# A change to a kernel

A Trainium2 kernel in raw Bass. Each change is traced through the code before it is run; then its result is given, and at the end why.

## The inputs

From the reference program:

~~~python
kernel_name = 'mk_flamingo_gated_d1_seqx_r4_439fe1'
~~~

The reference program's inputs, by name, type and shape:

~~~text
x: float32 [8, 256, 512]
ctx_2048: float32 [8, 256, 512]
g_xattn: float32 [1]
g_ffn: float32 [1]
L0_xattn_Wq: float32 [1024, 512]
L0_xattn_Wk: float32 [512, 128]
L0_xattn_Wv: float32 [512, 128]
L0_xattn_Wsk: float32 [512, 128]
L0_xattn_Wsv: float32 [512, 128]
L0_xattn_Wo: float32 [512, 512]
L0_ffn_w_router: float32 [512, 128]
L0_ffn_w_gate: float32 [512, 2048]
L0_ffn_w_up: float32 [512, 2048]
L0_ffn_w_down: float32 [256, 512]
L0_ffn_amplitudes: float32 [128, 8, 2]
L0_ffn_expert_scale: float32 [128]
L0_ffn_shared_w_gate: float32 [512, 512]
L0_ffn_shared_w_up: float32 [512, 512]
L0_ffn_shared_w_down: float32 [512, 512]
~~~

## The kernel

This version passes the check below. Parts that the changes do not touch are left out, as marked.

~~~python
from contextlib import ExitStack
import numpy as np
import concourse.bass as bass
from concourse import mybir
ALU = mybir.AluOpType
ACT = mybir.ActivationFunctionType
AX = mybir.AxisListType
F32 = mybir.dt.float32
F32R = mybir.dt.float32r
P = 128
B, T, HID = 8, 256, 512
H, HK = 32, 8
G = H // HK
# ... lines 14 to 16 left out
HQ = W // 2
HC = HID // P
TB = T // P
# ... lines 20 to 32 left out
NG = 4
# ... lines 34 to 57 left out
SPILLED = B - 4
LAG = 18
# ... lines 60 to 68 stand in the diff
EARLY_STATS = (11, 13)
# ... lines 70 to 85 stand in the diff
    b, rest = divmod(n - offset, UNITS)
    return b if rest == 0 and first <= b < B else None
def queries_due(n, r, part, after=0):
    if n == EARLY_Q[r][part] + after:
        return 1
    return due(n, Q_PROJ[r][part] + after, 2)
def stats_due(n, t):
    return 2 if n == EARLY_STATS[t] else due(n, STATS[t], 3)
# ... lines 94 to 103 left out
def x1_roots_slot(b):
    return wo_slots(b, 1)[-1] + (3 if b < B - 1 else 2)
# ... lines 106 to 112 stand in the diff
def batch_at(n, slot, first=0):
    found = [b for b in range(first, B) if b * UNITS + slot(b) == n]
    return found[0] if found else None
TILES_S = [(0, 0), (0, 1), (1, 0), (1, 1), (0, 2), (1, 2), (0, 3), (1, 3)] + [(n, t) for n in (2, 3) for t in range(4)]
ROUTED, ROUTER_PIECES = NG - 1, 6
LOAD_ROUTER, SPLIT_ROUTER, LAST_ROUTER = -12, (-6, -5), 34
ROUTER_AT = {s: divmod(i, ROUTER_PIECES) for i, s in enumerate((0, 3, 4, 5, 6, 7, 9, 11, 12, 13, 14, 15, 16, 17, 19, 20, 21, 22))}
ROUTED_AT = {max(s for s in ROUTER_AT if ROUTER_AT[s][0] == q) + 1: q for q in range(ROUTED)}
# ... lines 121 to 130 left out
def projections():
    order = [("k", 0, 0), ("v", 0, 0)] + [("q", 0, r) for r in range(G)] + [("k", 1, 0), ("q", 1, 0), ("q", 1, 1)]
    for n in range(SLOTS):
        jobs = [("k", due(n, K_PROJ[0], 2), 0)] + [("q", queries_due(n, i, 0), i) for i in range(G)]
        jobs += [("v", due(n, V_PROJ[0], 1), 0)]
        jobs += [("wo", batch_at(n, lambda b: wo_slots(b, t)[0]), t) for t in range(TB)]
        order += [job for job in jobs if job[1] is not None]
    return {job: n for n, job in enumerate(order)}
def turns():
# ... lines 140 to 153 stand in the diff
    base = -(-nc.sbuf_base // 64) * 64
    KIB = 1024
# ... lines 156 to 162 left out
    def little(name, shape, dt=F32):
        n = int(np.prod(shape[1:])) * 4
# ... lines 165 to 168 left out
    AT = {h: at(f"actT_{h}", (48 + n * 8) * KIB, [P, 2 * HC, T], F32R) for n, h in enumerate(("hi", "lo"))}
# ... lines 170 to 174 left out
    XN = at("xn_rows", 144 * KIB, [P, TB, HID])
# ... lines 176 to 186 left out
    X1 = at("x1_rows", 201 * KIB, [P, TB, HID])
    X1N = at("x1_normal", 208 * KIB, [P, TB, HID])
    XQ = at("row_quarters", 212 * KIB, [P, 4, TB, P])
# ... lines 190 to 253 left out
    ctx_first, ctx_in, x_in, x1_in = sem("ctx_first"), sem("ctx_in"), sem("x_in"), sem("x1_in")
# ... lines 255 to 259 left out
    stats_done, rstd_done, xn_done = sem("stats_done"), sem("rstd_done"), sem("xn_done")
    prep_t, prep_hi = sem("prep_t"), sem("prep_hi")
    q_mm, k_mm, v_mm, q_hi, k_hi = sem("q_mm"), sem("k_mm"), sem("v_mm"), sem("q_hi"), sem("k_hi")
    pj_done, turn_done = sem("pj_done"), sem("turn_done")
# ... lines 264 to 271 left out
    oT_hi, oT_lo, wo_mm, x1_ag, x1_rt, x1_n = (
        sem("oT_hi"), sem("oT_lo"), sem("wo_mm"), sem("x1_ag"), sem("x1_rt"), sem("x1_n"))
    xT_mm, xT_hi, x1_kept, xT_kept = sem("xT_mm"), sem("xT_hi"), sem("x1_kept"), sem("xT_kept")
    xT_in = [sem(f"xT_in{q}") for q in range(SPILLED // 2)]
    quarters_in, quarters_out, x_split = sem("quarters_in"), sem("quarters_out"), sem("x_split")
# ... lines 277 to 291 left out
    c_in = [sem("c_in0"), sem("c_in1")]
# ... lines 293 to 299 stand in the diff
    kv_d = [a[f"L0_xattn_{n}"].rearrange("(c p) n -> p c n", p=P) for n in ("Wsk", "Wk", "Wsv", "Wv")]
# ... lines 301 to 327 left out
    JOBS, TURNS, MOVES = projections(), turns(), moves()
# ... lines 329 to 332 left out
    def place(*job):
        return FIRST_BANKS[job] if job in FIRST_BANKS else PJ[:, JOBS[job] % 2, :]
    def turn_place(*job):
        kind, b, t = job
        if job == LAST_TURN:
            return PJ[:, len(JOBS) % 2, :]
        if kind == "prep" and b < 2 and t == 1:
            return (PJ[:, 0, :], FIRST_BANKS["k", 0, 0])[b]
        return PT_
    def passed(*job):
# ... lines 343 to 350 stand in the diff
        return slice(None), slice(HC, 2 * HC), slice(t * P, (t + 1) * P)
# ... lines 352 to 366 left out
    def chunks(v):
        return v.rearrange("p (c n) -> p c n", c=HC)
    def xT_place(h, b, t):
        if b < SPILLED:
            return XS[h][:, :, t * P:(t + 1) * P] if h == "hi" else XS[h][:, t]
        return XT[h][:, b, :, t * P:(t + 1) * P]
    def kept_loads(q):
        return 32 * min(2, SPILLED - 2 * q)
# ... lines 375 to 395 left out
    PART_JOBS = {job: n + 1 for n, job in enumerate(
# ... lines 397 to 412 left out
    def quarter(n, row, col):
        return raw[:, (EXPERT + n) % 2, col, row * HH * P:(row + 1) * HH * P]
    def w_source(n, w):
        return {B11: quarter(n, 0, 0), B21: quarter(n, 1, 0), B22: quarter(n, 1, 1)}.get(w, TS[:, max(w - T1, 0), :])
# ... lines 417 to 422 left out
    def _(sp):
        sp.dma_start(CTX[ctx_half(0)], ctx_t[:, 0, 0:HH]).then_inc(ctx_first, 16)
        sp.dma_start(CTX[ctx_half(1)], ctx_t[:, 0, HH:HC]).then_inc(ctx_in, 16)
        def weight(n):
# ... lines 427 to 430 left out
            if len(src.shape) == 3:
# ... lines 432 to 441 stand in the diff
            sp.dma_start(CTX[:], ctx_t[:, b]).then_inc(ctx_in, 16)
        def keep_k(b):
            if b == 0:
                sp.wait_ge(k_hi, 1)
            for j, (_, part) in enumerate(PASSES):
                if b > 0 or part == "lo":
                    sp.wait_ge(pj_done, passed("k", b, 0))
                sp.dma_start(k_kept_d[b % 2, :, j], K[part][:].rearrange("p j w s -> p (j w s)").bitcast(F32)
                             ).then_inc(k_kept, 16)
        def keep_q(b):
            sp.wait_ge(pj_done, passed("q", b, G - 1))
# ... lines 453 to 469 left out
        def stack_q_first(g):
            sp.wait_ge(pj_done, passed("q", 0, G - 1))
            wait_rows(sp, g)
            stack_q_direct(0, g, stack_in[g])
        def stack_q(b, g):
            sp.wait_ge(st_mm, (b - 1) * UNITS + NB * (g + 1))
            if straight(b):
                sp.wait_ge(pj_done, passed("q", b, G - 1))
                stack_q_direct(b, g, q_in[g])
                return
# ... lines 480 to 490 stand in the diff
            for dst, src in zip(raw_places(idx), (first, second)):
                sp.dma_start(dst.rearrange("p (c n) -> p c n", c=src.shape[1]), src).then_inc(raw_in[idx % 2], 16)
        def load_shared(n):
            load(SHARED + n, cols(a["L0_ffn_shared_w_gate"], n), cols(a["L0_ffn_shared_w_up"], n))
# ... lines 495 to 503 stand in the diff
        for n in range(FIRST_O, len(halves)):
# ... lines 505 to 511 left out
        for n in range(SLOTS):
# ... lines 513 to 518 left out
            b = due(n, KEEP_K, 2)
# ... lines 520 to 524 left out
            for g in range(HK):
                b = due(n, STACKED[g], 1)
                if b is not None:
                    stack_k(b, g)
                    stack_q(b, g)
            b = due(n, LOAD_ROWS, 3)
# ... lines 531 to 540 stand in the diff
                    sp.wait_ge(x1_n, TB * b)
                    sp.wait_ge(x1_kept, 16 * TB * b)
                else:
                    sp.wait_ge(prep_t, 2 * TB)
                sp.dma_start(X1[:], x_t[:, b]).then_inc(x1_in, 16)
            for t in range(TB):
                b = batch_at(n, lambda b: wo_slots(b, t)[-1] + 2)
# ... lines 548 to 557 stand in the diff
                sp.dma_start(xT_kept_d[b, 0].rearrange("p c n -> p (c n)"),
                             XS["hi"][:].rearrange("p c n -> p (c n)").bitcast(F32)).then_inc(xT_kept, 16)
# ... lines 560 to 566 left out
            if s == LOAD_ROUTER:
                sp.wait_ge(turn_done, passed("prep", B - 1, TB - 1))
                router = cols(a["L0_ffn_w_router"], 0)
                load(0, router[:, 0:2], router[:, 2:4])
            if s in XT_AT:
                m, j = XT_AT[s]
                sp.wait_ge(pj_done, passed("v", B - 1, 0) if j else passed("q", B - 1, G - 1))
# ... lines 574 to 591 left out
        for e in range(2):
            load(EXPERT + e, cols(a["L0_ffn_w_gate"], e), cols(a["L0_ffn_w_up"], e))
# ... lines 594 to 637 left out
    def _(pool):
# ... lines 639 to 667 left out
        def ctx_low(b, j):
            pool.wait_ge(ctx_hi, 2 * b + j + 1)
            pool.tensor_tensor(AT["lo"][ctx_half(j)], CTX[ctx_half(j)], AT["hi"][ctx_half(j)].bitcast(F32),
                               ALU.subtract).then_inc(ctx_lo, 1)
# ... lines 672 to 677 left out
        def o_low(p):
            c = p % HC
            pool.wait_ge(oT_hi, p + 1)
            pool.tensor_tensor(OT["lo"][:, :, c, :], OR[p % 2][:].rearrange("p (t n) -> p t n", t=TB),
                               OT["hi"][:, :, c, :].bitcast(F32), ALU.subtract).then_inc(oT_lo, 1)
        def normalise(b):
            for t in range(TB):
                n = b * TB + t
                pool.wait_ge(rstd_done, b + 2)
# ... lines 687 to 694 stand in the diff
                for g in range(HK):
                    pool.wait_ge(q_in[g], q_loads(1))
            if 1 <= b <= SPILLED:
                pool.wait_ge(xT_kept, 48 * b)
# ... lines 699 to 713 stand in the diff
                               ALU.subtract).then_inc(weights_pool, 1)
        def split_lo(idx):
            pool.wait_ge(w_hi, min(idx, EXPERT) * 2 + 2)
            for src, hi, lo in zip(raw_places(idx), split_places("hi", idx), split_places("lo", idx)):
                pool.tensor_tensor(lo, src, hi.bitcast(F32), ALU.subtract).then_inc(w_lo, 1)
        def difference(i):
# ... lines 720 to 722 left out
            link(pool.tensor_tensor(s3, v("a11", "hi"), v("a21", "hi"), ALU.subtract))
            link(pool.tensor_tensor(s3, s3, v("a11", "lo"), ALU.add))
            pool.tensor_tensor(s3, s3, v("a21", "lo"), ALU.subtract).then_inc(s_raw, 1)
            pool.wait_ge(s_raw, 2 * i + 1)
            link(pool.tensor_tensor(s2, v("a22", "hi"), s3, ALU.subtract))
            pool.tensor_tensor(s2, s2, v("a22", "lo"), ALU.add).then_inc(s_raw, 1)
# ... lines 729 to 735 stand in the diff
        pool.memset(half[:], -0.5).then_inc(ones_set, 1)
# ... lines 737 to 744 left out
        for n in range(SLOTS):
            for j in range(2):
                b = due(n, CTX_LOW[j], 2)
# ... lines 748 to 755 left out
            b = batch_at(n, x1_roots_slot)
# ... lines 757 to 763 left out
            for t in range(TB):
                b = batch_at(n, lambda b: x1_roots_slot(b) + (2 * t + 2 if b < B - 1 else 0))
                if b is not None:
                    x1_normalise(b, t)
# ... lines 768 to 777 stand in the diff
            if s == 28:
# ... lines 779 to 784 left out
        def sum_low(name, i):
# ... lines 786 to 788 left out
            pool.tensor_tensor(operand(name, "lo", c, g), two(R[SLOT[name, i]][:]), operand(name, "hi", c, g).bitcast(F32),
                               ALU.subtract).then_inc(s_lo, 1)
# ... lines 791 to 801 left out
        def sum4(i):
# ... lines 803 to 806 left out
            link(pool.tensor_tensor(dst, v("a12", "hi"), v("s2", "hi"), ALU.subtract))
            link(pool.tensor_tensor(dst, dst, v("a12", "lo"), ALU.add))
            pool.tensor_tensor(dst, dst, v("s2", "lo"), ALU.subtract).then_inc(s4_raw, 1)
        def weight_sums(n):
# ... lines 811 to 819 left out
            pool.tensor_tensor(t4, quarter(n, 1, 0), t2, ALU.subtract).then_inc(t_sums, 1)
        def weight_low(n, ws):
            for w in ws:
                pool.wait_ge(e_hi, 7 * n + W_ORDER.index(w) + 1)
                pool.tensor_tensor(WS[n % 2]["lo"][:, w, :], w_source(n, w), WS[n % 2]["hi"][:, w, :].bitcast(F32),
                                   ALU.subtract).then_inc(e_lo, 1)
# ... lines 826 to 840 left out
        pool.wait_ge(turn_done, len(TURNS))
# ... lines 842 to 867 left out
        for u in range(UNITS_E):
# ... lines 869 to 873 left out
            elif g == 0:
# ... lines 875 to 879 left out
    def _(act):
        def weights_high(n):
            act.wait_ge(stage_in[n % 8], 16 * (n // 8 + 1))
            act.activation(halves[n][1]["hi"], staged(n), ACT.Copy).then_inc(weights_hi, 1)
        def rows_out(g):
            if g == 0:
                act.wait_ge(consts_in, 48)
            act.activation(KS[:, g].rearrange("p i v w s -> p i (v w) s"),
                           key_rows[:].rearrange("p v w -> p (v w)").unsqueeze(1).unsqueeze(3).broadcast_to(
                               [P, NB, 2 * W, 2]),
                           ACT.Copy).then_inc(rows_act, 1)
            for r in range(G):
                act.activation(QS[:, g, :, :, r, :],
                               onehot[:].rearrange("p (f w) -> p f w", f=2).unsqueeze(1).broadcast_to([P, NB, 2, HQ]),
                               ACT.Copy, scale=slopes[:, g, r:r + 1]).then_inc(rows_act, 1)
# ... lines 895 to 899 left out
        def ctx_high(b, j):
            if b == 0:
                act.wait_ge((ctx_first, ctx_in)[j], 16)
            else:
                act.wait_ge(ctx_in, 16 * (b + 1))
# ... lines 905 to 916 stand in the diff
                act.wait_ge(k_kept, 16 * PARTS * b)
            act.activation(K["hi"][:].rearrange("p j w s -> p s (j w)"),
                           place("k", b, 0).rearrange("p (s n) -> p s n", s=2), ACT.Copy).then_inc(k_hi, 1)
        def q_high(b, r):
            if b == 2 and r == 0:
                first_stacked(act)
            elif b >= 3 and r == 0:
                act.wait_ge(q_kept, 16 * PARTS * (b - 2))
# ... lines 925 to 930 stand in the diff
        def stack_max(p):
# ... lines 932 to 944 left out
        def o_high(p):
# ... lines 946 to 949 left out
            elif c == 0:
                wait_split(act, len(halves) - 1)
# ... lines 952 to 959 stand in the diff
                act.wait_ge(q_mm, G * B)
# ... lines 961 to 967 stand in the diff
            if used:
                act.wait_ge(*used)
            for src, dst in zip(raw_places(idx), split_places("hi", idx)):
                act.activation(dst, src, ACT.Copy).then_inc(w_hi, 1)
        def logits_high(q):
            act.wait_ge(router_mm, q + 1)
            act.activation(logitsT[q][:], (PJ if q < ROUTED else PG)[:, q % 2, :], ACT.Copy).then_inc(logits_out, 1)
# ... lines 975 to 984 left out
        act.dma_start(chunks(staging(0)), halves[0][0]).then_inc(stage_in[0], 16)
# ... lines 986 to 1021 left out
        for n in range(SLOTS):
            for i in range(2):
                b = due(n, CTX_HIGH[i], 2)
                if b is not None:
                    ctx_high(b, i)
                b = due(n, PREP[i] + 1, 2)
                if b is not None:
                    prep_high(b, i)
            b = due(n, K_PROJ[2] + 1, 2)
# ... lines 1031 to 1036 left out
            for t in range(TB):
                b = batch_at(n, lambda b: x_split_slot(b, t))
                if b is not None:
                    x_high(b, t)
            if LAG <= n < END + LAG:
                exponentials(n - LAG)
# ... lines 1043 to 1048 stand in the diff
            if FIRST_O <= n - SPLIT_WO + FIRST_O < len(halves):
                weights_high(n - SPLIT_WO + FIRST_O)
# ... lines 1051 to 1057 left out
            if s == SPLIT_ROUTER[0]:
                split_hi(0, (xT_kept, 48 * SPILLED))
# ... lines 1060 to 1067 left out
            if n - END == LAST_ROUTER + 1:
                logits_high(ROUTED)
# ... lines 1070 to 1073 left out
        def sum_high(name, i):
# ... lines 1075 to 1078 left out
            act.activation(operand(name, "hi", c, g), two(R[SLOT[name, i]][:]), ACT.Copy).then_inc(s_hi, 1)
        def sum4_high(i):
            c, g = BLOCKS[i]
            act.wait_ge(s4_raw, i + 1)
            act.activation(operand("s4", "hi", c, g), two(TP[:, i // 2, i % 2, :]), ACT.Copy).then_inc(s4_hi, 1)
        def weight_high(n, ws):
            for w in ws:
                if w >= T1:
                    act.wait_ge(t_sums, n + 1)
                act.activation(WS[n % 2]["hi"][:, w, :], w_source(n, w), ACT.Copy).then_inc(e_hi, 1)
        def shared_hi(t):
# ... lines 1090 to 1092 left out
            act.activation(DL["hi"][:, t % 2], at_tile(hT, t), ACT.Copy).then_inc(sd_hi, 1)
# ... lines 1094 to 1113 left out
        def coeff_columns(q):
            act.wait_ge(coeff_t, q + 1)
            act.activation(coeffT[:, group_columns(q)], PC[q % 2], ACT.Copy).then_inc(coeff_out, 1)
        def coeff_rows():
            act.wait_ge(c_mm, 1)
            act.activation(cS, PC[NG % 2], ACT.Copy).then_inc(c_out, 1)
# ... lines 1120 to 1143 left out
        def pair_hi(i):
# ... lines 1145 to 1151 left out
            act.activation(pair_part("hi", i % 2), pair_rows(p), ACT.Copy).then_inc(d_hi, 1)
        def take(u, part, src, j):
            act.wait_ge(part_mm, multiplied(part, u))
            act.activation(TP[:, u % 2, j, :], src[:, u % 2, :], ACT.Copy).then_inc(taken, 1)
# ... lines 1156 to 1197 left out
    def _(dve):
# ... lines 1199 to 1203 left out
        def row_stats(b, t):
            if b == 1:
                dve.wait_ge(x1_in, 16)
            else:
                dve.wait_ge(x_in, 16 * max(b, 1))
# ... lines 1209 to 1211 left out
        def normalise(b, t):
# ... lines 1213 to 1215 left out
            rows = rows_of(b)[:, t, :]
            dve.tensor_scalar(rows, rows, mv[:, n, 0:1], rstd[:, n:n + 1],
                              ALU.subtract, ALU.mult).then_inc(xn_done, 1)
# ... lines 1219 to 1229 left out
        def weights_low(n):
            dve.wait_ge(weights_hi, n + 1)
            dve.tensor_tensor(halves[n][1]["lo"], staged(n), halves[n][1]["hi"].bitcast(F32),
                              ALU.subtract).then_inc(weights_dve, 1)
        def ctx_low(b, j):
            dve.wait_ge(ctx_hi, 2 * b + j + 1)
            dve.tensor_tensor(AT["lo"][ctx_half(j)], CTX[ctx_half(j)], AT["hi"][ctx_half(j)].bitcast(F32),
# ... lines 1237 to 1243 stand in the diff
            dve.tensor_tensor(K["lo"][:].rearrange("p j w s -> p s (j w)"),
                              place("k", b, 0).rearrange("p (s n) -> p s n", s=2),
                              K["hi"][:].bitcast(F32).rearrange("p j w s -> p s (j w)"), ALU.subtract
                              ).then_inc(pj_done, 1)
        def q_low(b, r):
            dve.wait_ge(q_hi, G * b + r + 1)
            dve.tensor_tensor(queries_of(b)["lo"][:, :, :, r, :].rearrange("p i f w -> p (i f) w"),
                              place("q", b, r)[:, 0:T].rearrange("p (c w) -> p c w", w=HQ),
                              queries_of(b)["hi"][:, :, :, r, :].rearrange("p i f w -> p (i f) w").bitcast(F32), ALU.subtract
                              ).then_inc(pj_done, 1)
        def v_out(b):
            dve.wait_ge(v_mm, 2 * (b + 1))
# ... lines 1256 to 1259 left out
        def v_turned_out(b):
# ... lines 1261 to 1263 left out
            dve.tensor_copy(VA[:, :, :, 0:D], turn_place("turn_v", b, 0).rearrange(
                "p (j g d) -> p j g d", j=NB, g=HK)).then_inc(turn_done, 1)
# ... lines 1266 to 1273 left out
        def max_halves(p):
# ... lines 1275 to 1279 left out
            dve.tensor_tensor(NMH[:, p % 2, 1], both, NMH[:, p % 2, 0].bitcast(F32), ALU.subtract).then_inc(nm_lo, 1)
# ... lines 1281 to 1293 left out
        def residual(b, t):
# ... lines 1295 to 1297 left out
            dve.wait_ge(x1_in, 16 * (b + 2))
            dve.wait_ge(wo_mm, n + 1)
            dve.scalar_tensor_tensor(out=X1[:, t, :], in0=place("wo", b, t), scalar=tg[:, 0:1],
                                     in1=X1[:, t, :], op0=ALU.mult, op1=ALU.add).then_inc(pj_done, 1)
        def x1_row_stats(b, t):
            n = b * TB + t
            dve.wait_ge(pj_done, passed("wo", b, t))
            link(dve.bn_stats(x1_stats[:, n, :], X1[:, t, :]))
            dve.bn_aggr(x1_mv[:, n, :], x1_stats[:, n, :]).then_inc(x1_ag, 1)
        def turn_quarters(rows, t, job):
            dve.wait_ge(quarters_in, 64 * (MOVES[job] + 1))
            dve.transpose(turned_tokens(rows[:, t, :]), XQ[:, :, t, :].rearrange("p b (c f) -> p b c f", c=HC)
# ... lines 1310 to 1317 stand in the diff
            return dve.tensor_tensor(dst, up_bank(q), SG[:, q % 2, :], ALU.mult).then_inc(prod_done, 1)
        def logits_rows(q):
            dve.wait_ge(logits_t, q + 1)
            ins = dve.tensor_copy(PR_[:, q * 4:(q + 1) * 4, 0:E], PT_.rearrange("p (t e) -> p t e", e=E))
            if q < ROUTED:
                ins.then_inc(turn_done, 1)
# ... lines 1324 to 1365 left out
        for n in range(SLOTS):
# ... lines 1367 to 1376 left out
            p = pair_due(n, O_BACK)
# ... lines 1378 to 1386 stand in the diff
            b = due(n, K_PROJ[2] + 1, 2)
# ... lines 1388 to 1393 left out
            b = due(n, V_PROJ[2] + 1, 1)
            if b is not None:
                v_out(b)
            b = due(n, TURN_V + 1)
            if b is not None:
                v_turned_out(b)
            for t in range(TB):
                b = batch_at(n, lambda b: wo_slots(b, t)[-1] + 2)
                if b is not None and b < B - 1:
                    x1_row_stats(b, t)
                b = batch_at(n, lambda b: wo_slots(b, t)[-1] + 1)
                if b is not None:
                    residual(b, t)
# ... lines 1407 to 1416 stand in the diff
                if b is not None:
# ... lines 1418 to 1436 left out
        def top_experts(step):
            w = per_tile
            if step == 0:
                dve.wait_ge(turn_done, len(TURNS))
                link(dve.tensor_reduce(w["row_max"][:], probs, AX.X, ALU.max))
            elif step == 1:
                dve.tensor_tensor(probs, probs, over(w["row_max"][:]), ALU.subtract).then_inc(shifted, 1)
            elif step == 4:
# ... lines 1445 to 1447 left out
            elif step == 5:
                link(dve.tensor_tensor(probs, probs, over(w["row_inv"][:]), ALU.mult))
            elif step in (6, 7):
# ... lines 1451 to 1454 left out
            elif step == 8:
# ... lines 1456 to 1469 left out
        def shared_lo(t):
            dve.wait_ge(sd_hi, t + 1)
            dve.tensor_tensor(DL["lo"][:, t % 2], at_tile(hT, t), DL["hi"][:, t % 2].bitcast(F32),
                              ALU.subtract).then_inc(sd_lo, 1)
# ... lines 1474 to 1491 left out
        def sum4_low(i):
# ... lines 1493 to 1496 left out
            dve.tensor_tensor(operand("s4", "lo", c, g), two(TP[:, i // 2, i % 2, :]), operand("s4", "hi", c, g).bitcast(F32),
                              ALU.subtract).then_inc(s4_lo, 1)
# ... lines 1499 to 1545 left out
        def pair_lo(i):
            dve.wait_ge(d_hi, i + 1)
            dve.tensor_tensor(pair_part("lo", i % 2), pair_rows(PAIR_ORDER[i]), pair_part("hi", i % 2).bitcast(F32),
                              ALU.subtract).then_inc(d_lo, 1)
# ... lines 1550 to 1578 left out
    def _(pe):
        def product(out, stat, mov, cs, before=None):
# ... lines 1581 to 1604 left out
        def take_turn(*job):
            kind, b, t = job
            if kind == "prep" and b < 2 and t == 1:
                if b == 1:
                    pe.wait_ge(pj_done, passed("k", 0, 0))
            elif job == LAST_TURN:
                pe.wait_ge(pj_done, passed("wo", B - 1, 0))
            elif TURNS[job] >= 1:
                pe.wait_ge(turn_done, TURNS[job])
            return turn_place(*job)
        def prep(b, t):
            dst = take_turn("prep", b, t)
            if b + t == 0:
                pe.wait_ge(ident_in, 16)
            pe.wait_ge(xn_done, TB * b + t + 1)
            for c in range(HC):
                ins = pe.transpose(dst[:, c * P:(c + 1) * P], rows_of(b)[:, t, c * P:(c + 1) * P], ident[:])
            ins.then_inc(prep_t, 1)
        def keys_values(job, b, src, steps=range(HC * PARTS)):
            dst = place(job, b, 0)
            m = 0 if job == "k" else 2
            if b == 0 and steps[0] == 0:
                wait_split(pe, HALF_K[src] if job == "k" else HALF_V[src])
            for i in steps:
                c, (w, x) = i // PARTS, PASSES[i % PARTS]
                if i == 0 and src == 0 and (job, b) == ("k", 1):
                    pe.wait_ge(turn_done, passed("prep", 0, TB - 1))
# ... lines 1632 to 1635 left out
                elif job == "k" and src == 1 and i == 0:
                    pe.wait_ge(turn_done, passed("prep", b, TB - 1))
                ins = pe.matmul(dst[:, src * T:(src + 1) * T], WKV[w][:, m + src, c, :], AT[x][:, src * HC + c, :],
                                start=i == 0, stop=i == HC * PARTS - 1, skip_group_check=True)
            if i == HC * PARTS - 1 and job == "v":
                ins.then_inc(v_mm, 1)
# ... lines 1642 to 1664 left out
        def turn_v(b):
            dst = take_turn("turn_v", b, 0)
            pe.wait_ge(pj_done, passed("v", b, 0))
# ... lines 1668 to 1707 left out
        def times_v(p):
            b = p // (HK // 2)
            pe.wait_ge(turn_done, passed("turn_v", b, 0))
# ... lines 1711 to 1730 left out
        def banks_back(b):
            if b == B - 2:
                pe.wait_ge(logits_out, ROUTED)
            elif b == B - 1:
                pe.wait_ge(prod_done, IN_PJ)
        def turn_x(b, t):
            dst = take_turn("x", b, t)
            pe.wait_ge(x1_n, TB * b + t + 1)
            for c in range(HC):
                ins = pe.transpose(dst[:, c * P:(c + 1) * P], X1N[:, t, c * P:(c + 1) * P], ident[:])
            ins.then_inc(xT_mm, 1)
# ... lines 1742 to 1745 left out
        def router(q, part, pieces):
            if part == 0:
                if q == 0:
                    pe.wait_ge(w_lo, 2)
                if q < TB:
                    pe.wait_ge(pj_done, passed("wo", B - 3, q))
                if q == 2:
# ... lines 1753 to 1762 stand in the diff
                        pieces)
# ... lines 1764 to 1778 left out
        def up(q, part=None):
            n, t = TILES_S[q]
            if part in (0, None):
                pe.wait_ge(w_lo, 2 * (SHARED + n) + 2)
                if q < TB:
                    pe.wait_ge(pj_done, passed("wo", B - 2, q))
# ... lines 1785 to 1792 left out
        def turn_logits(q):
            pe.wait_ge(logits_out, q + 1)
            if q < ROUTED:
                take_turn("logits", 0, q)
            else:
                pe.wait_ge(turn_done, len(TURNS))
# ... lines 1799 to 1804 left out
        for t in range(TB):
            prep(0, t)
# ... lines 1807 to 1811 left out
        for t in range(TB):
            prep(1, t)
# ... lines 1814 to 1816 left out
        for n in range(SLOTS):
# ... lines 1818 to 1823 left out
            if p is not None:
# ... lines 1825 to 1836 stand in the diff
            for part in range(3):
                b = due(n, K_PROJ[part], 2)
# ... lines 1839 to 1844 left out
                b = due(n, V_PROJ[part], 1)
# ... lines 1846 to 1872 left out
            if n - END == LAST_ROUTER:
                router(ROUTED, 0, 1)
# ... lines 1875 to 1967 left out
def constants():
    w = np.arange(W)
    slope = np.float32(4.0) * np.power(np.float32(2.0), np.float32(-8.0) * np.arange(H, dtype=np.float32) / np.float32(H))
    def top_bits(v):
        m, e = np.frexp(v)
        return np.ldexp(np.trunc(m * 256) / 256, e).astype(np.float32)
# ... lines 1974 to 1976 left out
    onehot, per_head = np.zeros((P, W), np.float32), np.zeros((P, H), np.float32)
    onehot[:W] = np.eye(W)
# ... lines 1979 to 1981 left out
    keys = np.zeros((P, 2, W), np.float32)
    for v in range(2):
        back = W * (1 - v)
        rel = w[None, :] - back - w[:, None]
        keys[:W, v] = np.where((rel <= 0) & (rel > -W), rel, MASKED)
        keys[FINE:FINE + 2, v] = w - back
        keys[TOP:TOP + 2, v] = 1.0
    return {
        "identity": np.eye(P, dtype=np.float32),
# ... lines 1991 to 1994 left out
def kernel(**inputs):
# ... lines 1996 to 1999 left out
    heads = inputs["L0_xattn_Wo"].reshape(HK // 2, 2, G, D, HID)
    inputs["L0_xattn_Wo"] = np.asarray(heads).transpose(0, 2, 1, 3, 4).reshape(HID, HID)
    turned = np.arange(HID).reshape(4, HC, HQ).transpose(1, 0, 2).reshape(HID)
# ... lines 2003 to 2009 stand in the diff
        v = np.ascontiguousarray(v)
# ... lines 2011 to 2015 left out
~~~

## The check

Each version is built for the chip and then run in the instruction-level simulator with its race detector on. The run must end, and the outputs must be finite and agree with the reference within bounds. A version can fail by a data race, a semaphore race, a deadlock, NaN or inf, wrong values, a read of memory that it has not written, or a refusal by the build. The simulator fills memory that was never written with NaN and refuses most reads of bytes that still belong to an earlier tile.

## Change 1, to the kernel above

~~~diff
--- before.py
+++ after.py
@@ -60,9 +60,9 @@
 PAIR = 2 * NB
 MAX_HALVES, NM_TURN, STACK_MAX = PAIR, PAIR + 1, PAIR + 2
 PV, O_TURN, O_BACK, O_HIGH = LAG + PAIR, LAG + PAIR + 1, LAG + PAIR + 3, LAG + PAIR + 4
-LOAD_ROWS, STATS = -66, (-56, -55)
+LOAD_ROWS, STATS = -61, (-51, -50)
 CTX_HIGH, CTX_LOW = (-42, -41), (-36, -36)
-PREP, K_PROJ, V_PROJ = (-39, -37), (-33, -32, -31), (-12, -11, -10)
+PREP, K_PROJ, V_PROJ = (-41, -37), (-33, -32, -31), (-12, -11, -10)
 Q_PROJ = ((-29, -28, -27), (-26, -25, -24), (-21, -20, -18), (-17, -16, -15))
 EARLY_Q = ((-1, -1, 7), (-1, -1, 8), (9, 10, 11), (12, 13, 14))
 PIECES = 8
@@ -70,16 +70,15 @@
 KEEP_K = K_PROJ[2] + 2
 TURN_V, TIMES_WO, LAST_WO = 19, ((56, 57, 59), (60, 61, 62)), ((56,), (59,))
 LATER_WO = ((57, 59, 60), (61, 62, 63))
-LOAD_X1, KEEP_X = 42, 81
+LOAD_X1, KEEP_X = 42, 84
 STACKED = tuple(NB * g + LAG + NB - UNITS for g in range(HK))
 SPLIT_WO = 12
 FIRST_STACK, WARM = 16 * (1 + PARTS), 7
 TANH, LOAD_GATES = 54, 44
 XT_AT = {-13: (0, 0), -12: (1, 0), -11: (2, 0), -9: (0, 1), -8: (1, 1), -5: (2, 1), -4: (3, 0), -1: (3, 1)}
-TURNED_ROWS = ("L0_ffn_w_router", "L0_ffn_w_gate", "L0_ffn_w_up", "L0_ffn_shared_w_gate", "L0_ffn_shared_w_up", "L0_xattn_Wq", "L0_xattn_Wk", "L0_xattn_Wv")
-MOVE_PREP, TURN_PREP = -44, (-39, -38)
-MOVE_X, TURN_X = 71, (76, 77)
-BY_TENSOR = [("x", B - 2), ("x", B - 1)]
+TURNED_ROWS = ("L0_ffn_w_router", "L0_ffn_w_gate", "L0_ffn_w_up", "L0_ffn_shared_w_gate", "L0_ffn_shared_w_up")
+MOVE_X, TURN_X = 71, (78, 79)
+BY_TENSOR = [("x", B - 3), ("x", B - 2), ("x", B - 1)]
 END = B * UNITS
 SLOTS = END + UNITS + 6
 def due(n, offset, first=0):
@@ -106,7 +105,7 @@
 def x_turn_slot(b, t):
     return (62, 63)[t] if b == B - 1 else (87, 91)[t] if b == SPILLED else (73, 77)[t]
 def x_split_slot(b, t):
-    return x_turn_slot(b, t) + 1 if b >= SPILLED and b != SPILLED + 1 else TURN_X[t] + 1
+    return x_turn_slot(b, t) + 1 if b >= SPILLED else TURN_X[t] + 1
 def wo_due(n, t, part):
     found = [b for b in range(B - 1) if b * UNITS + wo_slots(b, t)[part] == n]
     return found[0] if found else None
@@ -140,14 +139,14 @@
     order = [("prep", b, t) for b in range(2) for t in range(TB)]
     for n in range(SLOTS):
         jobs = [("prep", due(n, PREP[t], 2), t) for t in range(TB)] + [("turn_v", due(n, TURN_V), 0)]
-        jobs += [("x", batch_at(n, lambda b: x_turn_slot(b, t), B - 2), t) for t in range(TB)]
+        jobs += [("x", batch_at(n, lambda b: x_turn_slot(b, t), B - 3), t) for t in range(TB)]
         jobs += [("logits", 0 if n - END in LOGITS_AT else None, LOGITS_AT.get(n - END))]
         order += [job for job in jobs if job[1] is not None]
     return {job: n for n, job in enumerate(order)}
 def moves():
     order = []
     for n in range(SLOTS):
-        order += [job for job in (("x", due(n, MOVE_X)), ("prep", due(n, MOVE_PREP, 2))) if job[1] is not None and job not in BY_TENSOR]
+        order += [job for job in (("x", due(n, MOVE_X)),) if job[1] is not None and job not in BY_TENSOR]
     return {job: n for n, job in enumerate(order)}
 def build(nc, a, out):
     ctx = ExitStack()
@@ -293,7 +292,6 @@
     sd_hi, sd_lo, sd_mm, sd_out = sem("sd_hi"), sem("sd_lo"), sem("sd_mm"), sem("sd_out")
     d_hi, d_lo, d_mm, d_out, stored = sem("d_hi"), sem("d_lo"), sem("d_mm"), sem("d_out"), sem("stored")
     x_t = a["x"].rearrange("b (t p) d -> p b t d", p=P)
-    first_t = a["x_first"].rearrange("b (t p) d -> p b t d", p=P)
     ctx_t = a["ctx_2048"].rearrange("b p c n -> p b c n")
     wq_d = a["L0_xattn_Wq"].rearrange("(c p) n -> p c n", p=P)
     wo_d = a["L0_xattn_Wo"].rearrange("(c p) n -> p c n", p=P)
@@ -343,8 +341,6 @@
         return (JOBS[job] if job in JOBS else TURNS[job]) + 1
     def turned_tokens(rows):
         return rows.rearrange("p (c t b) -> p b c t", c=HC, b=4)
-    def turned_rows(b, t):
-        return turn_place("prep", b, t) if b < 2 else XN[:, t, :]
     def rows_of(b):
         return X1 if b == 1 else XN
     def tile_columns(t):
@@ -432,10 +428,7 @@
                 dst = chunks(dst)
             sp.dma_start(dst, src).then_inc(stage_in[n % 8], 16)
         def load_x(b):
-            if b > 2:
-                sp.wait_ge(turn_done, passed("prep", b - 1, TB - 1))
-            else:
-                sp.wait_ge(prep_t, TB)
+            sp.wait_ge(prep_t, TB * b if b > 2 else TB)
             sp.dma_start(XN[:], x_t[:, b]).then_inc(x_in, 16)
         def load_ctx(b):
             sp.wait_ge(ctx_lo, 2 * b)
@@ -480,11 +473,6 @@
             sp.wait_ge(q_kept, 16 * PARTS * (b - 1))
             sp.dma_start(QS[DATA:FINE, g].rearrange("p i f r w -> p (i f r w)").bitcast(F32),
                          q_kept_d[b % 2, g].rearrange("j d n -> (j d) n")).then_inc(q_in[g], 16)
-        def quarters(rows, job):
-            if MOVES[job] >= 1:
-                sp.wait_ge(quarters_out, TB * MOVES[job])
-            for q in range(4):
-                sp.dma_start(XQ[32 * q:32 * (q + 1)], rows[:, :, q * P:(q + 1) * P]).then_inc(quarters_in, 16)
         def load(idx, first, second):
             if 2 <= idx < EXPERT + 2:
                 sp.wait_ge(w_lo, (idx - 1) * 2)
@@ -495,9 +483,9 @@
         for n in range(1, FIRST_O):
             weight(n)
             if n == 2:
-                sp.dma_start(XN[:], first_t[:, 0]).then_inc(x_in, 16)
+                sp.dma_start(XN[:], x_t[:, 0]).then_inc(x_in, 16)
             if n == 9:
-                sp.dma_start(X1[:], first_t[:, 1]).then_inc(x1_in, 16)
+                sp.dma_start(X1[:], x_t[:, 1]).then_inc(x1_in, 16)
         load_ctx(1)
         load_x(2)
         keep_k(0)
@@ -531,10 +519,6 @@
             if b is not None:
                 load_x(b)
                 load_ctx(b)
-            b = due(n, MOVE_PREP, 2)
-            if b is not None:
-                sp.wait_ge(xn_done, TB * (b + 1))
-                quarters(XN, ("prep", b))
             b = due(n, LOAD_X1)
             if b is not None:
                 if b >= 1:
@@ -548,10 +532,6 @@
                 if b is not None:
                     sp.wait_ge(pj_done, passed("wo", b, t))
                     sp.dma_start(x1_kept_d[:, b, t], X1[:, t, :]).then_inc(x1_kept, 16)
-            b = due(n, MOVE_X)
-            if b is not None and b < B - 2:
-                sp.wait_ge(x1_n, TB * (b + 1))
-                quarters(X1N, ("x", b))
             b = due(n, KEEP_X)
             if b is not None and b < SPILLED:
                 sp.wait_ge(x_split, TB * (b + 1))
@@ -687,8 +667,8 @@
                 pool.tensor_scalar(XN[:, t, :], XN[:, t, :], mv[:, n, 0:1], rstd[:, n:n + 1],
                                    ALU.subtract, ALU.mult).then_inc(xn_done, 1)
         def x1_normalise(b, t):
-            if b == B - 1:
-                pool.wait_ge(xT_mm, TB)
+            if b > B - 3:
+                pool.wait_ge(xT_mm, TB * (b - B + 3))
             elif b >= 1:
                 pool.wait_ge(x_split, TB * b)
             elif t == 0:
@@ -699,15 +679,11 @@
             n = b * TB + t
             pool.wait_ge(x1_rt, b + 1)
             dst, src = X1N[:, t, :], X1[:, t, :]
-            if b >= B - 2:
+            if b >= B - 3:
                 dst = dst.rearrange("p (j q f) -> p q j f", j=HC, q=4)
                 src = src.rearrange("p (q j f) -> p q j f", j=HC, q=4)
             pool.tensor_scalar(dst, src, x1_mv[:, n, 0:1], x1_rstd[:, n:n + 1],
                                ALU.subtract, ALU.mult).then_inc(x1_n, 1)
-        def x_low(b, t):
-            pool.wait_ge(xT_hi, TB * b + t + 1)
-            pool.tensor_tensor(xT_place("lo", b, t), chunks(X1N[:, t, :]), xT_place("hi", b, t).bitcast(F32),
-                               ALU.subtract).then_inc(x_split, 1)
         def weights_low(n):
             pool.wait_ge(weights_hi, n + 1)
             pool.tensor_tensor(halves[n][1]["lo"], staged(n), halves[n][1]["hi"].bitcast(F32),
@@ -729,7 +705,7 @@
         def first_difference():
             pool.wait_ge(st_mm, END)
             pool.wait_ge(xT_in[0], kept_loads(0))
-            pool.wait_ge(x_split, TB * (SPILLED + 2))
+            pool.wait_ge(turn_done, passed("x", SPILLED + 1, TB - 1))
             difference(0)
         pool.memset(VA[:, 0], 1.0).then_inc(ones_set, 1)
         pool.memset(VA[:, 1:NB], 1.0).then_inc(ones_set, 1)
@@ -768,10 +744,6 @@
             p = split_due(n)
             if p is not None:
                 o_low(p)
-            for t in range(TB):
-                b = batch_at(n - 1, lambda b: x_split_slot(b, t))
-                if b is not None and b < B - 2:
-                    x_low(b, t)
             s = n - (END - UNITS)
             if s == SPLIT_ROUTER[1]:
                 split_lo(0)
@@ -905,12 +877,8 @@
                 act.wait_ge(v_mm, 2 * b - 1)
             act.activation(AT["hi"][ctx_half(j)], CTX[ctx_half(j)], ACT.Copy).then_inc(ctx_hi, 1)
         def prep_high(b, t):
-            if b < 2:
-                act.wait_ge(prep_t, TB * b + t + 1)
-            else:
-                act.wait_ge(quarters_out, TB * MOVES["prep", b] + t + 1)
-                act.wait_ge(v_mm, 2 * b)
-            act.activation(AT["hi"][tile_columns(t)], chunks(turned_rows(b, t)), ACT.Copy).then_inc(prep_hi, 1)
+            act.wait_ge(prep_t, TB * b + t + 1)
+            act.activation(AT["hi"][tile_columns(t)], chunks(turn_place("prep", b, t)), ACT.Copy).then_inc(prep_hi, 1)
         def k_high(b):
             act.wait_ge(k_mm, b + 1)
             if b >= 1:
@@ -925,6 +893,14 @@
             act.wait_ge(q_mm, G * b + r + 1)
             act.activation(queries_of(b)["hi"][:, :, :, r, :].rearrange("p i f w -> p (i f) w"),
                            place("q", b, r)[:, 0:T].rearrange("p (c w) -> p c w", w=HQ), ACT.Copy).then_inc(q_hi, 1)
+        def quarter(rows, q, job):
+            if q == 0 and MOVES[job] >= 1:
+                act.wait_ge(quarters_out, TB * MOVES[job])
+            if q == 0 and job[0] == "x":
+                act.wait_ge(x1_n, TB * (job[1] + 1))
+            elif q == 0:
+                act.wait_ge(xn_done, TB * (job[1] + 1))
+            act.dma_start(XQ[32 * q:32 * (q + 1)], rows[:, :, q * P:(q + 1) * P]).then_inc(quarters_in, 16)
         def max_out(n):
             act.wait_ge(nm_t, n + 1)
             act.activation(NMT[:, n % 4, :], PM, ACT.Copy).then_inc(nm_out, 1)
@@ -952,8 +928,8 @@
             act.activation(OT["hi"][:, :, c, :], OR[p % 2][:].rearrange("p (t n) -> p t n", t=TB), ACT.Copy
                            ).then_inc(oT_hi, 1)
         def x_high(b, t):
-            if b >= B - 2:
-                act.wait_ge(xT_mm, TB * (b - B + 2) + t + 1)
+            if b >= B - 3:
+                act.wait_ge(xT_mm, TB * (b - B + 3) + t + 1)
             else:
                 act.wait_ge(quarters_out, TB * MOVES["x", b] + t + 1)
             if b == SPILLED and t == 0:
@@ -961,7 +937,7 @@
                 act.wait_ge(v_mm, 2 * B)
             if t == 0 and 1 <= b < SPILLED:
                 act.wait_ge(xT_kept, 48 * b)
-            act.activation(xT_place("hi", b, t), chunks(turn_place("x", b, t) if b >= B - 2 else X1N[:, t, :]), ACT.Copy
+            act.activation(xT_place("hi", b, t), chunks(turn_place("x", b, t) if b >= B - 3 else X1N[:, t, :]), ACT.Copy
                            ).then_inc(xT_hi, 1)
         def split_hi(idx, used=None):
             act.wait_ge(raw_in[idx % 2], (idx - idx % 2) * 16 + 32)
@@ -1043,6 +1019,10 @@
             p = pair_due(n, NM_TURN)
             if p is not None:
                 max_out(p)
+            for q in range(4):
+                b = due(n, MOVE_X + q)
+                if b is not None and b < B - 3:
+                    quarter(X1N, q, ("x", b))
             p = pair_due(n, STACK_MAX)
             if p is not None:
                 stack_max(p)
@@ -1237,7 +1217,7 @@
                               ALU.subtract).then_inc(ctx_lo, 1)
         def prep_low(b, t):
             dve.wait_ge(prep_hi, TB * b + t + 1)
-            dve.tensor_tensor(AT["lo"][tile_columns(t)], chunks(turned_rows(b, t)),
+            dve.tensor_tensor(AT["lo"][tile_columns(t)], chunks(turn_place("prep", b, t)),
                               AT["hi"][tile_columns(t)].bitcast(F32), ALU.subtract).then_inc(turn_done, 1)
         def k_low(b):
             dve.wait_ge(k_hi, b + 1)
@@ -1310,8 +1290,9 @@
                           ).then_inc(quarters_out, 1)
         def x_low(b, t):
             dve.wait_ge(xT_hi, TB * b + t + 1)
-            dve.tensor_tensor(xT_place("lo", b, t), chunks(turn_place("x", b, t)),
-                              xT_place("hi", b, t).bitcast(F32), ALU.subtract).then_inc(turn_done, 1)
+            dve.tensor_tensor(xT_place("lo", b, t), chunks(turn_place("x", b, t) if b >= B - 3 else X1N[:, t, :]),
+                              xT_place("hi", b, t).bitcast(F32), ALU.subtract
+                              ).then_inc(turn_done if b >= B - 3 else x_split, 1)
         def times(q, dst):
             dve.wait_ge(silu_done, q + 1)
             dve.wait_ge(up_mm, q + 1)
@@ -1378,9 +1359,6 @@
             if p is not None:
                 o_back_turn(p)
             for t in range(TB):
-                b = due(n, TURN_PREP[t], 2)
-                if b is not None:
-                    turn_quarters(XN, t, ("prep", b))
                 b = due(n, PREP[t] + 1, 2)
                 if b is not None:
                     prep_low(b, t)
@@ -1407,10 +1385,10 @@
                     if b == B - 1:
                         x1_row_stats(b, t)
                 b = due(n, TURN_X[t])
-                if b is not None and b < B - 2:
+                if b is not None and b < B - 3:
                     turn_quarters(X1N, t, ("x", b))
-                b = batch_at(n - 1, lambda b: x_turn_slot(b, t))
-                if b is not None and b >= B - 2:
+                b = batch_at(n - 1, lambda b: x_split_slot(b, t) - (b >= B - 3))
+                if b is not None:
                     x_low(b, t)
             for t in range(TB):
                 b = stats_due(n, t)
@@ -1753,10 +1731,9 @@
                     pe.wait_ge(logits_out, 1)
                 if q < SPILLED // 2:
                     pe.wait_ge(xT_in[q], kept_loads(q))
-                elif q < ROUTED:
-                    pe.wait_ge(x_split, TB * 2 * (q + 1))
                 else:
-                    pe.wait_ge(turn_done, passed("x", B - 1, TB - 1))
+                    pe.wait_ge(x_split, TB * (B - 3))
+                    pe.wait_ge(turn_done, passed("x", min(2 * q + 1, B - 1), TB - 1))
                 if q == ROUTED:
                     pe.wait_ge(silu_done, FIRST_TILES)
             ins = third((PJ if q < ROUTED else PG)[:, q % 2, :], lambda h, c: WR[h][:, c * P:(c + 1) * P], tokens(q), HC, part,
@@ -1825,12 +1802,16 @@
                 turn_max(p)
             if LAG <= n < END + LAG:
                 scores_turned(n - LAG)
+            for t in range(TB):
+                b = due(n, PREP[t], 2)
+                if b is not None:
+                    prep(b, t)
             b = due(n, TURN_V)
             if b is not None:
                 turn_v(b)
             for t in range(TB):
                 b = batch_at(n, lambda b: x_turn_slot(b, t))
-                if b is not None and b >= B - 2:
+                if b is not None and b >= B - 3:
                     turn_x(b, t)
             if n < PIECES:
                 queries(1, 1, n, PIECES)
@@ -2003,7 +1984,6 @@
     for name in TURNED_ROWS:
         rows = np.asarray(inputs[name])
         inputs[name] = np.concatenate([rows[:len(rows) - HID], rows[len(rows) - HID:][turned]])
-    inputs["x_first"] = np.asarray(inputs["x"])[:2, :, turned]
     ctx = np.asarray(inputs["ctx_2048"]).transpose(0, 2, 1).reshape(B, HC, P, T)
     inputs["ctx_2048"] = ctx.transpose(0, 2, 1, 3)
     for name, v in {**inputs, **constants()}.items():
~~~

### Trace

1. Hunks, in order.
- Constants: LOAD_ROWS -61, STATS (-51, -50), PREP (-41, -37), KEEP_X 84, TURN_X (78, 79). Wq, Wk, Wv leave TURNED_ROWS; batch B-3 = 5 joins BY_TENSOR; MOVE_PREP and TURN_PREP go.
- `x_split_slot`, `turns()`, `moves()`: batch 5 becomes a PE turn; prep leaves MOVES.
- `first_t`, `turned_rows`, `x_first` go; batches 0 and 1 load from `x_t`.
- sp: `load_x` waits `prep_t`; both quarter moves go.
- pool: `x1_normalise` waits `xT_mm` for b = 6, 7 and permutes b = 5; `x_low` leaves; `first_difference` waits `turn_done`.
- act: `prep_high` reads PSUM for every b and loses the `v_mm` wait; `quarter` issues XQ moves; `x_high` counts from 5.
- dve: `prep_low` reads PSUM; `x_low` covers all batches; XN quarter turns go.
- pe: `prep` for b >= 2, `turn_x` for b = 5, router waits.

2. Slot numbers. `reshape(4, HC, HQ)` of 512 gives HQ = 32 and W = 64; with T = 256 a batch has four blocks, so UNITS is taken as HK*4 = 32. This fits Wo slots 56 to 62 after a last pair starting at 24.

3. Feature order. Does any contraction now mix permuted and natural features? `prep` transposes natural columns c*128..c*128+127, `wq_d` is split "(c p)", and Wk, Wv keep natural rows. All batches' XN/X1 come from `x_t`. For b = 5, X1N[j,q,f] takes source q*128 + j*32 + f, and `turned[j,q,f]` is the same number, so the FFN rows still agree. Closed.

4. PT_ order. The TURNS list appends prep, turn_v, x within a slot; PE calls prep, turn_v, turn_x in that order; DVE does `prep_low`, `v_turned_out`, `x_low`. First trips: preps 0 to 3, turn_v(0) index 4 at slot 19, prep(2,0) index 5 at 23, prep(2,1) index 6 at 27. PE at 23 waits `turn_done` 5, given by DVE at slot 20; at 27 it waits 6, given at 24. Middle: prep(5,0) at 119, after turn_v(3) at 115. Late: prep(7) at 183 and 187, turn_v(6) 211, x5 at 233 and 237, turn_v(7) 243, x6 265 and 269, x7 286 and 287. No two share a slot. Each overwrite of PT_ follows the previous DVE read, and that DVE read follows the ACT read through `prep_hi` or `xT_hi`. No bank conflict among these accesses.

5. The lost `act.wait_ge(v_mm, 2 * b)`. Can ACT overwrite AT's x half while V of b-1 still reads it? V_PROJ(b-1) ends at 32b-42; prep(b,0) is at 32b-41; for b = 2 that is 22 against 23. Queries of b-1 end at 32b-47, and batch 1's early queries at slot 14. So every reader precedes the transpose in PE's stream. The Trainium skill's TensorE page says MATMULs start and complete in program order, and that a transpose is a MATMUL. Thus `prep_t` reaching TB*b+1 implies those reads are over; `prep_hi` carries the same order to DVE's AT lo write.

6. XN reuse. `sp.wait_ge(prep_t, TB * b if b > 2 else TB)`: b = 3 waits 6, meaning prep(2) has read XN; b = 7 waits 14, prep(6). b = 2 waits 2, since batch 1 sits in X1. Load slot 35 for b = 3 follows PE slot 27; stats at 45 want `x_in` 48, the third load. PE prep(3,0) at 55 waits `xn_done` 7. The Pool slot calling `normalise` is left out; the printed stats come nine slots or more before the prep. `load_ctx(3)` waits `ctx_lo` 6, reached at 28.

7. Moves on ACT. Quarter 0 at 32b+71 waits `x1_n` TB*(b+1), and `quarters_out` TB*MOVES; Pool normalises at 65 and 67. Quarters 1 to 3 follow on the same queue after those waits. DVE at 78 waits 64*(MOVES+1), which needs the full total of all four DMAs, and the next set starts only after `quarters_out`. The DMA page's warning against partial counts of a shared semaphore is therefore met. MOVES for b = 0 to 4 is 0 to 4, so no index is missing. Shapes: 32*4*2*128 equals 128*2*128. DMA from ACT is already used for staging.

8. Does the name `quarter` in act capture the three-argument `quarter(n, row, col)` of build? `w_source` lives in build's scope and resolves there, and Pool's calls do too. Printed ACT code reaches it only through `w_source`.

9. `x_low` on DVE. For b = 0: turns 78 and 79, `x_high` 79 and 80, `x_low` at n-1 = 79 and 80, so slots 80 and 81. SP's KEEP_X 84 waits `x_split` 2. Batch 1's `x_high` at 111 waits `xT_kept` 48 before XS hi is rewritten, and XS lo follows via `xT_hi`. b = 4: moves 199 to 202, turns 206 and 207, high 216 and 220, low 217 and 221. Pool's `x1_normalise(5)` at 225 waits `x_split` 10. b = 5 subtracts one from its split slot, giving x_turn+1: 234 and 238. `xT_hi` order is 0 to 7. Operands are SBUF/SBUF or PSUM/SBUF, legal for DVE: at most one PSUM tensor input.

10. `x1_normalise(6)` waits `xT_mm` 2, so turn_x(5) has read X1N; b = 7 waits 4. `x_high(5,0)` waits 1, `x_high(7,1)` waits 6. XT's overwrite was released by `x_high(4)` waiting `q_mm` 32 and `v_mm` 16, whose last producers are at slots 209 and 214.

11. Totals. `x_split` ends at 10 = TB*(B-3), which the router waits for. Router q = 2 adds passed("x",5,1), q = 3 passed("x",7,1). `first_difference` lost its own count of 12: does it still cover batch 4? Pool itself waited `x_split` 10 in `x1_normalise(5)`, and the new `turn_done` wait covers batch 5. `turn_done` increments match TURNS, which gained two x entries and two DVE increments. A left-out wait on the old `x_split` total cannot be examined.

12. Removed SP waits. `LOAD_X1` keeps `x1_n` and `x1_kept`; `LOAD_ROUTER` keeps passed("prep", 7, 1), which now follows PE's last XN read. Printed SP stores carry their own waits. Cyclic waiting: each new wait names a producer in an earlier slot, or in the same slot where ACT and DVE run behind PE's issue, so no cycle appears.

13. Weighing. No printed line yields a fault. The riskiest access is ACT's AT write without `v_mm`, closed by `act.wait_ge(prep_t, TB * b + t + 1)` with PE's completion order. What remains is left-out code that may hold an old count or slot. The forecast is a pass.

Verdict before the run: it passes the check (chance of passing: 80 in 100).

### Result

The version passed the check. It also gave the right result on a Trainium2 chip.

## Why change 1 passed

A near version deadlocked:

~~~text
DeadlockException: Deadlock detected!
simulate(): machine quiescent with 43 timeline(s) still parked — deadlock:
  core 0 I-1202: parked on SemWait { wait: SyncWait { sync_type: semaphore, id: 170, ant_name: Some("inv_done"), wait_mode: sem_ge_imm, wait_value: Some(7), wait_reg: None }, receive_overhead_ns: 8 }
  core 0 I-2490: parked on SemWait { wait: SyncWait { sync_type: semaphore, id: 186, ant_name: Some("quarters_out"), wait_mode: sem_ge_imm, wait_value: Some(4), wait_reg: None }, receive_overhead_ns: 4 }
[cut]
~~~

From that version to this one (the hunks that bear on the fault; 12 others are left out):

~~~diff
--- before.py
+++ after.py
@@ -78,7 +78,6 @@
 XT_AT = {-13: (0, 0), -12: (1, 0), -11: (2, 0), -9: (0, 1), -8: (1, 1), -5: (2, 1), -4: (3, 0), -1: (3, 1)}
 TURNED_ROWS = ("L0_ffn_w_router", "L0_ffn_w_gate", "L0_ffn_w_up", "L0_ffn_shared_w_gate", "L0_ffn_shared_w_up")
-MOVE_PREP, TURN_PREP = -44, (-39, -38)
 MOVE_X, TURN_X = 71, (78, 79)
-BY_TENSOR = [("x", B - 2), ("x", B - 1)]
+BY_TENSOR = [("x", B - 3), ("x", B - 2), ("x", B - 1)]
 END = B * UNITS
 SLOTS = END + UNITS + 6
@@ -148,5 +147,5 @@
     order = []
     for n in range(SLOTS):
-        order += [job for job in (("x", due(n, MOVE_X)), ("prep", due(n, MOVE_PREP, 2))) if job[1] is not None and job not in BY_TENSOR]
+        order += [job for job in (("x", due(n, MOVE_X)),) if job[1] is not None and job not in BY_TENSOR]
     return {job: n for n, job in enumerate(order)}
 def build(nc, a, out):
~~~

The easiest place to break was the bookkeeping for the `XQ` moves. This change deletes the quarter moves for prep, so `moves()` must stop listing them: `order += [job for job in (("x", due(n, MOVE_X)),)`. The first x job then has index 0. `if q == 0 and MOVES[job] >= 1` skips the wait, and batches 0 to 4 take indices 0 to 4, each matched by two `quarters_out` increments from `turn_quarters`.

The near version kept `("prep", due(n, MOVE_PREP, 2))` with `MOVE_PREP` -44. UNITS is 32 (inferred), so prep of batches 2 and 3 fall at slots 20 and 52, before x of batch 0 at slot 71, which gets index 2. ACT's `quarter` then waits for `quarters_out` at TB*2 = 4. No prep move raises it, as the parked wait shows, and the x turns come after that wait. The message prints I-2490 parked on `quarters_out` at 4. I-1202 on `inv_done` at 7 is likely downstream; its lines are left out.

The rule comes from the code and the message: a job index used as a semaphore total must count only jobs that increment it. `AT` reuse also holds, through `act.wait_ge(prep_t, TB * b + t + 1)` and TensorE's program-order completion, which a skill page states.

The trace in hindsight. Steps 7 and 9 misplace Pool's normalise. The printed Wo tuples for t = 1 before the last batch end at 62 or 63, so `x1_roots_slot` is 65 or 66, and the added `2 * t + 2` gives 67 and 69 (or 68 and 70), not 65 and 67; batch 5 starts at 227 or 228, not 225. Those slots still lie before the move at 71 and after the `x_low` at 221, so both conclusions hold. Step 7 decided it: "MOVES for b = 0 to 4 is 0 to 4, so no index is missing" recounts correctly and is exactly where the near version failed. Step 13 ranked the `AT` write as riskier; the near run points to the move indices instead. Step 2 inferred UNITS; which Wo tuple a batch takes rests on `wo_slots`, which is left out. Steps 6, 8, 11 and 12 also left something to unprinted lines: the slot of `normalise`, other uses of `quarter`, any old `x_split` total, and any wait not shown. The pass settles these for the simulator; the chip result reports a right output.

To carry over. When a change removes some jobs from a shared buffer's sequence, check that the list whose indices become semaphore totals drops the same jobs, and recompute the first remaining job's wait.
